# A change to a kernel

A Trainium2 kernel in Tile for eight cores. Each change is traced through the code before it is run; then its result is given, and at the end why.

## The inputs

From the reference program:

~~~python
kernel_name = 'mk_prb_d1_jaxref_r8_add70f'
~~~

The reference program's inputs, by name, type and shape, before any split over the cores:

~~~text
L0_attn_hidden_states: bfloat16 [4, 1024, 128]
L0_attn_W_q: bfloat16 [128, 128]
L0_attn_W_k: bfloat16 [128, 128]
L0_attn_W_v: bfloat16 [128, 128]
L0_attn_W_b: bfloat16 [128, 4]
L0_attn_conv_w_q: bfloat16 [128, 4]
L0_attn_conv_w_k: bfloat16 [128, 4]
L0_attn_conv_w_v: bfloat16 [128, 4]
L0_attn_fir_short_w: bfloat16 [4, 32, 3]
L0_attn_fir_long_w: bfloat16 [4, 32, 31]
L0_attn_W_fuse1: bfloat16 [512, 256]
L0_attn_b_fuse1: bfloat16 [256]
L0_attn_W_fuse2: bfloat16 [256, 16]
L0_attn_b_fuse2: bfloat16 [16]
L0_attn_others_log_tau: bfloat16 [4]
L0_attn_norm_w: bfloat16 [32]
L0_attn_W_o: bfloat16 [128, 128]
L0_ffn_Wgate: bfloat16 [128, 8]
L0_ffn_bgate: bfloat16 [8]
L0_ffn_W1: bfloat16 [8, 128, 256]
L0_ffn_b1: bfloat16 [8, 256]
L0_ffn_W2: bfloat16 [8, 128, 256]
L0_ffn_b2: bfloat16 [8, 256]
L0_ffn_Wg: bfloat16 [8, 256, 256]
L0_ffn_bg: bfloat16 [8, 256]
L0_ffn_Wl: bfloat16 [8, 256, 256]
L0_ffn_bl: bfloat16 [8, 256]
L0_ffn_W3: bfloat16 [8, 256, 128]
L0_ffn_b3: bfloat16 [8, 128]
~~~

## The kernel

This version passes the check below. Lines that stand in the diff are not repeated here, as marked.

~~~python
import numpy as np
import ml_dtypes
import concourse.bass as bass
import concourse.tile as tile
from concourse import mybir
from concourse.libnrt import PhysicalAddress
from concourse.replica_groups import get_dma_mask_from_physical, logical_to_physical_core_id
BF = mybir.dt.bfloat16
F32 = mybir.dt.float32
ALU = mybir.AluOpType
AF = mybir.ActivationFunctionType
AX = mybir.AxisListType
POOL = mybir.EngineType.Pool
X = "L0_attn_hidden_states"
LEVELS = (2, 4, 8, 16, 32, 64)
# ... lines 16 to 22 stand in the diff
    blocks = {}
    blocks["ident"] = (r == c) * 1.0
    low = (r == c + 1) & (c % 2 == 0)
    blocks["m2l"] = low * 1.0
    blocks["m2u"] = low.T * 1.0
    for b in LEVELS:
        same = (r // (2 * b)) == (c // (2 * b))
        blocks["mu%d" % b] = (same & ((r // b) % 2 == 0) & ((c // b) % 2 == 1)) * 1.0
    blocks["mA"] = (c >= r) * 1.0
    hb = (r // 32) == (c // 32)
    blocks["bo"] = hb * 1.0
    blocks["bo2"] = hb * 2.0
    blocks["bo32"] = hb / 32.0
    blocks["ones"] = np.ones((128, 128))
    blocks["zero"] = np.zeros((128, 128))
    names = list(blocks)
    arr = np.concatenate([blocks[n] for n in names], axis=1).astype(ml_dtypes.bfloat16)
    return names, np.ascontiguousarray(arr)
def _route(arm, rank):
    me = int(arm) % 128
    base = arm.logical - arm.logical % 8
    phys = logical_to_physical_core_id(base + rank, arm.node_id_4)
    pa = PhysicalAddress.from_phys(phys, node_id=arm.node_id_4)
    return dict(pid=pa.pnc, routing_id=pa.rid, dma_engine_mask=get_dma_mask_from_physical(me, phys))
def kernel(tc, ins, outs):
    nc = tc.nc
    V, S, G, PE, SP = nc.vector, nc.scalar, nc.gpsimd, nc.tensor, nc.sync
    I = {k[3:]: v for k, v in ins.items()}
    x = ins[X]
    out = outs[0]
# ... lines 53 to 59 stand in the diff
        cp = es.enter_context(tc.tile_pool(name="cp", bufs=1))
        wp = es.enter_context(tc.tile_pool(name="wp", bufs=2))
        psA = es.enter_context(tc.tile_pool(name="psA", bufs=4, space=bass.MemoryType.PSUM))
        psF = es.enter_context(tc.tile_pool(name="psF", bufs=3, space=bass.MemoryType.PSUM))
        psO = es.enter_context(tc.tile_pool(name="psO", bufs=1, space=bass.MemoryType.PSUM))
        dp = es.enter_context(tc.tile_pool(name="dp", bufs=1, space=bass.MemoryType.DRAM))
        def ct(name, shape, dt=BF):
# ... lines 67 to 97 stand in the diff
        SP.dma_start(out=wgate[:], in_=I["ffn_Wgate"][:, :])
        bgate = ct("bgate", [128, 8])
        SP.dma_start(out=bgate[:], in_=I["ffn_bgate"][:].partition_broadcast(128))
        fsw = ct("fsw", [128, 3])
# ... lines 102 to 111 stand in the diff
        Wl = ct("Wl", [128, 8, 2, 256])
        W3 = ct("W3", [128, 8, 2, 128])
        b3 = ct("b3", [8, 128])
        wf1 = ct("wf1", [128, 4, 256])
        wf2 = ct("wf2", [128, 2, 16])
        bf2 = ct("bf2", [128, 16])
# ... lines 118 to 183 stand in the diff
            V.tensor_mul(wf[:, i], wqkv[:, i, :].unsqueeze(1).to_broadcast([128, 4, 128]),
                         cw[:, i, :].rearrange("p (c j) -> p j c", j=4))
        kT = ct("kT", [128, N])
        qT = ct("qT", [128, N])
        vT = ct("vT", [128, 32 + N])
        for i, dst in ((1, kT[:]), (0, qT[:]), (2, vT[:, 32:])):
            p = pa()
            for j in range(4):
                PE.matmul(p[:], lhsT=wf[:, i, j], rhs=xnT[:, HALO - 3 + j:HALO - 3 + j + N], start=(j == 0), stop=(j == 3))
            S.activation(dst, p[:], AF.Silu)
        p = pa()
        for j in range(4):
            PE.matmul(p[:, 0:32], lhsT=wf[:, 2, j], rhs=xnT[:, HALO - 35 + j:HALO - 3 + j], start=(j == 0), stop=(j == 3))
        S.activation(vT[:, 0:32], p[:, 0:32], AF.Silu)
        wbr = ct("wbr", [128, 4, 32])
        V.tensor_copy(wbr[:], wb[:].unsqueeze(2).to_broadcast([128, 4, 32]))
        p = pa()
        PE.matmul(p[:], lhsT=wbr[:].rearrange("p h c -> p (h c)"), rhs=xo, start=True, stop=True)
        sb = ct("sb", [128, N])
        thb = ct("thb", [128, N], F32)
        S.activation(thb[:], p[:], AF.Tanh, scale=0.5)
        V.tensor_scalar(thb[:], thb[:], 1.0, 1e-18, ALU.add, ALU.max)
        S.activation(thb[:], thb[:], AF.Ln)
# ... lines 207 to 214 stand in the diff
        rk = ct("rk", [128, N])
        rq = ct("rq", [128, N])
        p = pa()
        PE.matmul(p[:], lhsT=C["bo2"], rhs=sqk[:], start=True, stop=True)
        tmp_rk = ct("tmp_rk", [128, N], F32)
        rsqrt(rk[:], p[:], 1, tmp_rk[:])
        V.tensor_mul(rk[:], rk[:], sb[:])
        V.tensor_mul(kp[:], kT[:], rk[:])
        p = pa()
# ... lines 224 to 233 stand in the diff
            return ap.unsqueeze(1).to_broadcast([128, 4, ap.shape[-1]])
        def halves(ap, b, which):
            return ap.rearrange("p t (n two b) -> p t n two b", two=2, b=b)[:, :, :, which, :]
# ... lines 237 to 242 stand in the diff
            for t in range(4):
# ... lines 244 to 256 stand in the diff
            for t in range(4):
                PE.transpose(p[:, t * 128:(t + 1) * 128], src[:, t * 128:(t + 1) * 128], ident)
# ... lines 259 to 317 stand in the diff
        for t in range(4):
            PE.matmul(p[:, t * 128:(t + 1) * 128], lhsT=Wn[:, t], rhs=Kt[:, t], start=True, stop=False)
            PE.matmul(p[:, t * 128:(t + 1) * 128], lhsT=ident, rhs=ident, start=False, stop=True)
        V.tensor_mul(Gt[:], p[:].rearrange("p (t j) -> p t j", t=4), bct(C["bo"]))
        p = pa()
        for t in range(4):
            PE.matmul(p[:, t * 128:(t + 1) * 128], lhsT=Kt[:, t], rhs=Ud[:, t], start=True, stop=True)
        V.tensor_mul(Nt[:], p[:].rearrange("p (t j) -> p t j", t=4), bct(C["bo"]))
        SPt = [None]
        xs = ct("SP1", [128, 256])
# ... lines 328 to 334 stand in the diff
            xs2 = ct("SP%d" % (t + 1), [128, 256])
            p = pa()
            PE.matmul(p[:, 0:w], lhsT=Gt[:, t], rhs=SPt[t][:, 0:w], start=True, stop=True)
            V.tensor_add(xs2[:, 0:128], p[:, 0:128], Nt[:, t])
            if t < 3:
                S.copy(xs2[:, 128:256], p[:, 128:256])
            SPt.append(xs2)
        Send = SPt[4][:, 0:128]
        for arm in tc.SwitchCoreId([POOL], n=128):
            rank = arm.logical % 8
            if rank % 2 == 0:
                r = _route(arm, rank + 1)
                ccm.remote_dma(recvS[:], Send, remote_sem=semS, **r)
            else:
                src = logical_to_physical_core_id(arm.logical - 1, arm.node_id_4)
                ne = bin(get_dma_mask_from_physical(src, int(arm) % 128)).count("1")
                ccm.wait_inc(semS, ne, acquire=[recvS[:]])
        qt = ct("qt", [128, N])
        p = pa()
        for t in range(4):
            for h in range(4):
# ... lines 356 to 362 stand in the diff
        S.copy(qp[:, 128:512], p[:, 128:512])
        pd = pa()
        PE.matmul(pd[:], lhsT=C["zero"], rhs=qn[:], start=True, stop=False, skip_group_check=True)
        for t in range(4):
            ts = slice(128 * t, 128 * t + 128)
            for h in range(4):
                PE.matmul(pd[32 * h:32 * h + 32, ts], lhsT=Ud[:, t, 32 * h:32 * h + 32], rhs=AT[:, h, t], start=False, stop=False, tile_position=(0, 32 * h), skip_group_check=True)
            if t:
                PE.matmul(pd[:, ts], lhsT=SPt[t][:, 0:128], rhs=qt[:, ts], start=False, stop=False, skip_group_check=True)
# ... lines 372 to 377 stand in the diff
            V.tensor_scalar(dg[:, j], ident, sc, None, ALU.mult)
        fl = ct("fl", [128, N])
        fs = ct("fs", [128, N])
        p = pf()
        for j in range(3):
            PE.matmul(p[:], lhsT=dg[:, 31 + j], rhs=vT[:, 32 - 2 + j:32 - 2 + j + N], start=(j == 0), stop=(j == 2))
        S.copy(fs[:], p[:])
        p = pf()
# ... lines 386 to 395 stand in the diff
            for k, r in enumerate((xo, fs[:], fl[:], dT[:])):
                PE.matmul(p[:], lhsT=wf1[:, k, f * 128:(f + 1) * 128], rhs=r, start=(k == 0), stop=(k == 3))
            S.activation(hid[:, f], p[:], AF.Gelu, bias=bT[:, 64 + f:65 + f])
        p = pa()
        for t in range(4):
            for f in range(2):
                PE.matmul(p[:, t * 16:(t + 1) * 16], lhsT=hid[:, f, t * 128:(t + 1) * 128], rhs=wf2[:, f], start=(f == 0), stop=(f == 1))
        lg = ct("lg", [128, 4, 4, 4], F32)
        V.tensor_add(lg[:].rearrange("p t h j -> p t (h j)"), p[:, 0:64].rearrange("p (t c) -> p t c", t=4), bct(bf2[:]))
        zt = ct("zt", [128, 16, 4], F32)
        lgv = lg[:].rearrange("p t h j -> p (t h) j")
        V.tensor_mul(zt[:, :, 0:3].rearrange("p (t h) j -> p t h j", t=4), lg[:, :, :, 0:3],
                     itau[:].unsqueeze(1).unsqueeze(3).to_broadcast([128, 4, 4, 3]))
        mx = ct("mx", [128, 16], F32)
        V.tensor_reduce(mx[:], zt[:, :, 0:3], axis=AX.X, op=ALU.max)
        V.tensor_tensor(zt[:, :, 0:3], zt[:, :, 0:3], mx[:].unsqueeze(2).to_broadcast([128, 16, 3]), ALU.subtract)
        V.tensor_copy(zt[:, :, 3:4], lgv[:, :, 3:4])
        th = ct("th", [128, 16, 4], F32)
        S.activation(th[:], zt[:], AF.Tanh, scale=0.5)
        den = ct("den", [128, 16, 3], F32)
        ex = ct("ex", [128, 16, 3], F32)
        V.tensor_scalar(den[:], th[:, :, 0:3], -1.0, 1.0, ALU.mult, ALU.add)
        V.reciprocal(den[:], den[:])
        V.scalar_tensor_tensor(ex[:], th[:, :, 0:3], 1.0, den[:], ALU.add, ALU.mult)
        sm = ct("sm", [128, 16], F32)
        V.tensor_reduce(sm[:], ex[:], axis=AX.X, op=ALU.add)
        pr = ct("pr", [128, 16], F32)
        V.tensor_scalar(pr[:], th[:, :, 3], 0.5, 0.5, ALU.mult, ALU.add)
        pv_ = ct("pv_", [128, 16], F32)
        V.tensor_scalar(pv_[:], pr[:], 0.09, 0.9, ALU.mult, ALU.add)
        V.tensor_mul(pv_[:], pv_[:], pr[:])
        wgt = ct("wgt", [128, 16], F32)
        V.tensor_scalar(wgt[:], pv_[:], -1.0, 1.0, ALU.mult, ALU.add)
        V.reciprocal(sm[:], sm[:])
        V.tensor_mul(wgt[:], wgt[:], sm[:])
        pp = ct("pp", [128, 16, 4])
        V.tensor_mul(pp[:, :, 0:3], ex[:], wgt[:].unsqueeze(2).to_broadcast([128, 16, 3]))
# ... lines 433 to 439 stand in the diff
            for t in range(4):
                PE.matmul(p[:, t * 128:(t + 1) * 128], lhsT=ppr[:, j, t].rearrange("p h c -> p (h c)"), rhs=ident, start=True, stop=True)
            V.tensor_mul(acc[:, j], src, p[:])
        o = ct("o", [128, N])
        V.tensor_add(acc[:, 0], acc[:, 0], acc[:, 1])
# ... lines 445 to 451 stand in the diff
        tmp_orn = ct("tmp_orn", [128, N], F32)
        rsqrt(orn[:], p[:], 0, tmp_orn[:])
        on = ct("on", [128, N])
        V.tensor_mul(on[:], o[:], orn[:])
        nwf = ct("nwf", [128, 1], F32)
# ... lines 457 to 538 stand in the diff
        for arm in tc.SwitchCoreId([POOL], n=128):
            rank = arm.logical % 8
            if rank:
                ccm.remote_dma(recv[:, rank, :], out_sb[:].rearrange("p t d -> p (t d)"), remote_sem=semO, **_route(arm, 0))
            else:
                tot = 0
                for r in range(1, 8):
                    src = logical_to_physical_core_id(arm.logical + r, arm.node_id_4)
                    tot += bin(get_dma_mask_from_physical(src, int(arm) % 128)).count("1")
                ccm.wait_inc(semO, tot, acquire=[recv[:]])
        of = out[:, :, :].rearrange("b s d -> (b s) d").rearrange("(r p t) d -> p r (t d)", r=8, t=4)
        SP.dma_start(out=of[:, 0, :], in_=out_sb[:].rearrange("p t d -> p (t d)"))
        SP.dma_start(out=of[:, 1:8, :], in_=recv[:, 1:8, :])
~~~

## The check

Each version is built for the chip and then run in the instruction-level simulator with its race detector on. The run must end, and the outputs must be finite and agree with the reference within bounds. A version can fail by a data race, a semaphore race, a deadlock, NaN or inf, wrong values, a read of memory that it has not written, or a refusal by the build. The simulator fills memory that was never written with NaN and refuses most reads of bytes that still belong to an earlier tile. Tile gives a tile its slot at its first write; tiles of one tag take their slots in the order in which the code first writes them, while other ready work may be reordered; a deadlock over slots is found when the kernel is built.

## Change 1, to the kernel above

~~~diff
--- before.py
+++ after.py
@@ -16,7 +16,7 @@
 HALO = 64
 N = 512
 def input_shard_spec():
-    return {X: (("core_a", "core_b"), None, None)}
+    return {X: (("core_a", "core_b"), "hbm", None)}
 def _consts():
     i = np.arange(128)
     r, c = i[:, None], i[None, :]
@@ -53,7 +53,6 @@
     names, arr = _consts()
     NCONST = arr.shape[1]
     cdram = nc.inline_tensor(arr, name="kconsts")
-    hdram = nc.inline_tensor(np.repeat(np.arange(2, dtype=np.float32)[:, None], 128, axis=1).reshape(256, 1), name="khalf")
     from contextlib import ExitStack
     es = ExitStack()
     with es:
@@ -67,31 +66,42 @@
             return cp.tile(shape, dt, name=name)
         def pa(dt=F32):
             return psA.tile([128, 512], dt, name="pa", tag="pa")
-        def pf():
-            return psF.tile([128, 512], F32, name="pf", tag="pf")
-        half = SP.partition_id() % 2
+        def py_():
+            return pa()[:, 0:256]
+        def pf(dt=F32):
+            return psF.tile([128, 512], dt, name="pf", tag="pf")
+        x_h = ct("x_h", [HALO, 128])
+        x_snd = ct("x_snd", [HALO, 128])
+        recvS = ct("recvS", [128, 128])
+        recv = ct("recv", [128, 8, 512])
+        out_sb = ct("out_sb", [128, 4, 128])
+        x_tm = ct("x_tm", [128, 4, 128])
+        SP.dma_start(out=x_tm[:], in_=x[0].rearrange("(p t) d -> p t d", t=4))
+        S.dma_start(out=x_snd[:], in_=x[0, 512 - HALO:512, :])
+        G.memset(x_h[:].bitcast(F32), 0.0)
+        G.memset(recvS[:].bitcast(F32), 0.0)
+        G.memset(recv[:, 0:3].bitcast(F32), 0.0)
+        V.memset(recv[:, 3:8].bitcast(F32), 0.0)
+        ccm = es.enter_context(tc.collective(replica_groups=[list(range(8))], shared_outs=[x_h[:], recvS[:], recv[:]], sems=3))
+        semH, semS, semO = ccm.sems
         epsb = ct("epsb", [128, 4], F32)
         for i, v in enumerate((1e-5, 2e-6, 1e-6, 0.0)):
             V.memset(epsb[:, i:i + 1], v)
+        S.preload_act_table_set("natural_log_exp_and_others")
         def rsqrt(dst, src, ei, tmp):
             n = src.shape[0]
             S.activation(tmp, src, AF.Ln, bias=epsb[0:n, ei:ei + 1])
-            S.activation(dst, tmp, AF.Exp, scale=-0.5)
-        x_tm = ct("x_tm", [128, 4, 128])
-        x_h = ct("x_h", [HALO, 128])
-        hmask = ct("hmask", [128, 1], F32)
-        SP.dma_start(out=x_tm[:], in_=x[0, bass.ds(half * 512, 512), :].rearrange("(p t) d -> p t d", t=4))
-        SP.dma_start(out=x_h[:], in_=x[0, 512 - HALO:512, :])
+            return S.activation(dst, tmp, AF.Exp, scale=-0.5)
         cb = ct("cb", [128, NCONST])
-        S.dma_start(out=cb[:], in_=cdram[:, :])
+        SP.dma_start(out=cb[:], in_=cdram[:, :])
         C = {n: cb[:, i * 128:(i + 1) * 128] for i, n in enumerate(names)}
-        SP.dma_start(out=hmask[:], in_=hdram[bass.ds(half * 128, 128), :])
         ident = C["ident"]
         wqkv = ct("wqkv", [128, 3, 128])
         cw = ct("cw", [128, 3, 512])
-        for i, (w, c) in enumerate((("attn_W_q", "attn_conv_w_q"), ("attn_W_k", "attn_conv_w_k"), ("attn_W_v", "attn_conv_w_v"))):
+        ld = ((0, "attn_W_q", "attn_conv_w_q"), (1, "attn_W_k", "attn_conv_w_k"), (2, "attn_W_v", "attn_conv_w_v"))
+        for i, w, c in (ld[1], ld[0], ld[2]):
             SP.dma_start(out=wqkv[:, i, :], in_=I[w][:, :])
-            S.dma_start(out=cw[:, i, :], in_=I[c][:, :].rearrange("c j -> (c j)").partition_broadcast(128))
+            G.dma_start(out=cw[:, i, :], in_=I[c][:, :].rearrange("c j -> (c j)").partition_broadcast(128))
         wb = ct("wb", [128, 4])
         SP.dma_start(out=wb[:], in_=I["attn_W_b"][:, :])
         wgate = ct("wgate", [128, 8])
@@ -102,10 +112,6 @@
         flw = ct("flw", [128, 31])
         SP.dma_start(out=fsw[:], in_=I["attn_fir_short_w"][:, :, :].rearrange("h c j -> (h c) j"))
         SP.dma_start(out=flw[:], in_=I["attn_fir_long_w"][:, :, :].rearrange("h c j -> (h c) j"))
-        brow = ct("brow", [66, 128])
-        for i, n in enumerate(("b1", "b2", "bg", "bl")):
-            SP.dma_start(out=brow[16 * i:16 * i + 16, :], in_=I["ffn_" + n][:, :].rearrange("e (k f) -> (e k) f", f=128))
-        SP.dma_start(out=brow[64:66, :], in_=I["attn_b_fuse1"][:].rearrange("(k f) -> k f", f=128))
         W1 = ct("W1", [128, 8, 256])
         W2 = ct("W2", [128, 8, 256])
         Wg = ct("Wg", [128, 8, 2, 256])
@@ -118,66 +124,62 @@
         ltau = ct("ltau", [128, 4])
         nw = ct("nw", [128, 1])
         wo = ct("wo", [128, 128])
+        brow = ct("brow", [66, 128])
         def load_ffn(lo, hi):
             SP.dma_start(out=W1[:, lo:hi], in_=I["ffn_W1"][lo:hi].rearrange("e h f -> h e f"))
             SP.dma_start(out=W2[:, lo:hi], in_=I["ffn_W2"][lo:hi].rearrange("e h f -> h e f"))
-            for e in range(lo, hi):
-                SP.dma_start(out=Wg[:, e], in_=I["ffn_Wg"][e].rearrange("(k h) f -> h k f", h=128))
-                SP.dma_start(out=Wl[:, e], in_=I["ffn_Wl"][e].rearrange("(k h) f -> h k f", h=128))
-                SP.dma_start(out=W3[:, e], in_=I["ffn_W3"][e].rearrange("(k h) f -> h k f", h=128))
-        load_ffn(0, 1)
-        SP.dma_start(out=b3[:], in_=I["ffn_b3"][:, :])
+            for Wt, n in ((Wg, "Wg"), (Wl, "Wl"), (W3, "W3")):
+                SP.dma_start(out=Wt[:, lo:hi].rearrange("h e k f -> h (e k) f"), in_=I["ffn_" + n][lo:hi].rearrange("e (k h) f -> h (e k) f", h=128))
+        for i, n in enumerate(("b1", "b2", "bg", "bl")):
+            SP.dma_start(out=brow[16 * i:16 * i + 16, :], in_=I["ffn_" + n][:, :].rearrange("e (k f) -> (e k) f", f=128))
+        SP.dma_start(out=brow[64:66, :], in_=I["attn_b_fuse1"][:].rearrange("(k f) -> k f", f=128))
+        SP.dma_start(out=ltau[:], in_=I["attn_others_log_tau"][:].partition_broadcast(128))
+        load_ffn(0, 2)
         SP.dma_start(out=wf1[:], in_=I["attn_W_fuse1"][:, :].rearrange("(k p) f -> p k f", p=128))
         SP.dma_start(out=wf2[:], in_=I["attn_W_fuse2"][:, :].rearrange("(k p) f -> p k f", p=128))
         SP.dma_start(out=bf2[:], in_=I["attn_b_fuse2"][:].partition_broadcast(128))
-        SP.dma_start(out=ltau[:], in_=I["attn_others_log_tau"][:].partition_broadcast(128))
+        load_ffn(2, 5)
         for h in range(4):
             SP.dma_start(out=nw[32 * h:32 * h + 32, :], in_=I["attn_norm_w"][:].rearrange("(c o) -> c o", o=1))
         SP.dma_start(out=wo[:], in_=I["attn_W_o"][:, :])
-        load_ffn(1, 4)
-        load_ffn(4, 8)
-        recvS = ct("recvS", [128, 128])
-        G.memset(recvS[:].bitcast(F32), 0.0)
-        recv = ct("recv", [128, 8, 512])
-        G.memset(recv[:].bitcast(F32), 0.0)
-        out_sb = ct("out_sb", [128, 4, 128])
-        ccm = es.enter_context(tc.collective(replica_groups=[list(range(8))], shared_outs=[recvS[:], recv[:]], sems=2))
-        semS, semO = ccm.sems
+        SP.dma_start(out=b3[:], in_=I["ffn_b3"][:, :])
+        load_ffn(5, 8)
+        for arm in tc.SwitchCoreId([POOL], n=128):
+            rank = arm.logical % 8
+            if rank % 2 == 0:
+                ccm.remote_dma(x_h[:], x_snd[:], remote_sem=semH, **_route(arm, rank + 1))
+            else:
+                src = logical_to_physical_core_id(arm.logical - 1, arm.node_id_4)
+                ne = bin(get_dma_mask_from_physical(src, int(arm) % 128)).count("1")
+                ccm.wait_inc(semH, ne, acquire=[x_h[:]])
         Uo = ct("Uo", [128, 6, 4, 4, 128])
         G.memset(Uo[:].bitcast(F32), 0.0)
         Yb = ct("Yb", [128, 5, 4, 4, 128])
         G.memset(Yb[:].bitcast(F32), 0.0)
-        itau = ct("itau", [128, 4], F32)
-        S.activation(itau[:], ltau[:], AF.Exp, scale=-1.0)
         st = ct("st", [128, 5, 6], F32)
         mv = ct("mv", [128, 5, 2], F32)
         rstd = ct("rstd", [128, 5], F32)
-        V.bn_stats(st[0:HALO, 4], x_h[:])
-        V.bn_aggr(mv[0:HALO, 4], st[0:HALO, 4])
         for t in range(4):
             V.bn_stats(st[:, t], x_tm[:, t, :])
             V.bn_aggr(mv[:, t], st[:, t])
         lnv = ct("lnv", [128, 5], F32)
         rsqrt(rstd[:, 0:4], mv[:, 0:4, 1], 0, lnv[:, 0:4])
+        xn = ct("xn", [128, 5, 128])
+        for t in range(4):
+            V.tensor_scalar(xn[:, t], x_tm[:, t, :], mv[:, t, 0:1], rstd[:, t:t + 1], ALU.subtract, ALU.mult)
+        V.bn_stats(st[0:HALO, 4], x_h[:])
+        V.bn_aggr(mv[0:HALO, 4], st[0:HALO, 4])
         rsqrt(rstd[0:HALO, 4:5], mv[0:HALO, 4:5, 1], 0, lnv[0:HALO, 4:5])
-        V.tensor_mul(rstd[0:HALO, 4:5], rstd[0:HALO, 4:5], hmask[0:HALO, :])
-        xn = ct("xn", [128, 5, 128])
         V.tensor_scalar(xn[0:HALO, 4], x_h[:], mv[0:HALO, 4, 0:1], rstd[0:HALO, 4:5], ALU.subtract, ALU.mult)
-        for t in range(4):
-            V.tensor_scalar(xn[:, t], x_tm[:, t, :], mv[:, t, 0:1], rstd[:, t:t + 1], ALU.subtract, ALU.mult)
         xnT = ct("xnT", [128, HALO + N])
         xT = ct("xT", [128, N])
+        pn = pa(BF)
+        for t in range(4):
+            PE.transpose(pn[:, t * 128:(t + 1) * 128], xn[:, t], ident)
+        V.tensor_copy(xnT[:, HALO:].rearrange("d (p t) -> d t p", t=4), pn[:].rearrange("d (t p) -> d t p", t=4))
         ph = pa(BF)
         PE.transpose(ph[:, 0:HALO], xn[0:HALO, 4], ident[0:HALO, 0:HALO])
         V.tensor_copy(xnT[:, 0:HALO], ph[:, 0:HALO])
-        pn = pa(BF)
-        for t in range(4):
-            PE.transpose(pn[:, t * 128:(t + 1) * 128], xn[:, t], ident)
-        V.tensor_copy(xnT[:, HALO:].rearrange("d (p t) -> d t p", t=4), pn[:].rearrange("d (t p) -> d t p", t=4))
-        px = pa(BF)
-        for t in range(4):
-            PE.transpose(px[:, t * 128:(t + 1) * 128], x_tm[:, t], ident)
-        S.copy(xT[:].rearrange("d (p t) -> d t p", t=4), px[:].rearrange("d (t p) -> d t p", t=4))
         xo = xnT[:, HALO:]
         wf = ct("wf", [128, 3, 4, 128])
         for i in (1, 0, 2):
@@ -207,8 +209,8 @@
         S.activation(sb[:], thb[:], AF.Exp, scale=0.5)
         sqk = ct("sqk", [128, N])
         sqq = ct("sqq", [128, N])
-        G.tensor_mul(sqk[:], kT[:], kT[:])
-        G.tensor_mul(sqq[:], qT[:], qT[:])
+        V.tensor_mul(sqk[:], kT[:], kT[:])
+        V.tensor_mul(sqq[:], qT[:], qT[:])
         kp = ct("kp", [128, N])
         qn = ct("qn", [128, N])
         vp = ct("vp", [128, N])
@@ -224,10 +226,17 @@
         PE.matmul(p[:], lhsT=C["bo"], rhs=sqq[:], start=True, stop=True)
         tmp_rq = ct("tmp_rq", [128, N], F32)
         rsqrt(rq[:], p[:], 2, tmp_rq[:])
+        itau = ct("itau", [128, 4], F32)
+        last_exp = S.activation(itau[:], ltau[:], AF.Exp, scale=-1.0)
         V.tensor_mul(qn[:], qT[:], rq[:])
         V.tensor_mul(vp[:], vT[:, 32:], sb[:])
-        T = ct("T", [128, 4, 4, 128])
-        TT = ct("TT", [128, 4, 4, 128])
+        TTT = ct("TTT", [128, 4, 1152])
+        def Tv(h, w):
+            return TTT[:, h, 512 * w:512 * w + 512].rearrange("p (t j) -> p t j", t=4)
+        def upd(h, b):
+            q = 512 + b
+            v = TTT[:, h, 0:2 * q].rearrange("p (w q) -> p w q", w=2)[:, :, 0:512]
+            return v.rearrange("p w (n two b) -> p w n two b", two=2, b=b)[:, :, :, 0, :]
         nM = ct("nM", [128, 4, 4, 128])
         AT = ct("AT", [128, 4, 4, 128])
         def bct(ap):
@@ -237,6 +246,8 @@
         def mask_half(ap, b, which):
             m = ap.rearrange("p (n two b) -> p n two b", two=2, b=b)[:, :, which, :]
             return m.unsqueeze(1).to_broadcast([128, 4, 128 // (2 * b), b])
+        i2 = names.index("m2l")
+        m2lu = cb[:, i2 * 128:(i2 + 2) * 128]
         for h in range(4):
             hs = slice(32 * h, 32 * h + 32)
             p = pa()
@@ -244,13 +255,17 @@
                 ts = slice(128 * t, 128 * t + 128)
                 PE.matmul(p[:, ts], lhsT=kp[hs, ts], rhs=kp[hs, ts], start=True, stop=True)
             S.activation(nM[:, h].rearrange("p t j -> p (t j)"), p[:], AF.Copy, scale=-1.0)
-            G.tensor_mul(T[:, h], nM[:, h], bct(C["m2l"]))
-            G.tensor_add(T[:, h], T[:, h], bct(ident))
-            G.tensor_mul(TT[:, h], nM[:, h], bct(C["m2u"]))
-            G.tensor_add(TT[:, h], TT[:, h], bct(ident))
-            for li, b in enumerate(LEVELS):
-                eng = V if li < 2 else G
-                eng.tensor_mul(halves(Uo[:, li, h], b, 1), halves(nM[:, h], b, 1), mask_half(C["mu%d" % b], b, 1))
+            V.tensor_mul(TTT[:, h, 0:1024].rearrange("p (w t j) -> p w t j", w=2, t=4),
+                         nM[:, h].unsqueeze(1).to_broadcast([128, 2, 4, 128]),
+                         m2lu.rearrange("p (w j) -> p w j", w=2).unsqueeze(2).to_broadcast([128, 2, 4, 128]))
+            V.tensor_add(TTT[:, h, 0:1024].rearrange("p (n j) -> p n j", n=8), TTT[:, h, 0:1024].rearrange("p (n j) -> p n j", n=8),
+                         ident.unsqueeze(1).to_broadcast([128, 8, 128]))
+            for li, b in enumerate(LEVELS[:3]):
+                V.tensor_mul(halves(Uo[:, li, h], b, 1), halves(nM[:, h], b, 1), mask_half(C["mu%d" % b], b, 1))
+        for li, b in enumerate(LEVELS):
+            if li >= 3:
+                for h in range(4):
+                    G.tensor_mul(halves(Uo[:, li, h], b, 1), halves(nM[:, h], b, 1), mask_half(C["mu%d" % b], b, 1))
         B = ct("B", [128, 4, 4, 64])
         for src, o in ((kp, 32), (vp, 0)):
             p = pa(BF)
@@ -259,59 +274,57 @@
             S.copy(B[:, :, :, o:o + 32], p[:].rearrange("p (t h d) -> p t h d", t=4, h=4))
         Kt = ct("Kt", [128, 4, 128])
         G.tensor_copy(Kt[:].rearrange("p t (h d) -> p t h d", h=4), B[:, :, :, 32:64])
+        def two(ap, b, which):
+            return ap.rearrange("p (n two b) -> p n two b", two=2, b=b)[:, :, which, :]
         for li, b in enumerate(LEVELS[:5]):
             last = b == 32
             for h in range(4):
-                py = pa()
-                yv = py[:, 0:256].rearrange("p (t n b) -> p t n b", t=4, b=b)
+                py = py_()
+                yv = py[:].rearrange("p (t n b) -> p t n b", t=4, b=b)
                 for t in range(4):
-                    PE.matmul(yv[:, t], lhsT=Uo[:, li, h, t], rhs=T[:, h, t].rearrange("p (n two b) -> p n two b", two=2, b=b)[:, :, 0, :], start=True, stop=True)
+                    PE.matmul(yv[:, t], lhsT=Uo[:, li, h, t], rhs=two(Tv(h, 0)[:, t], b, 0), start=True, stop=True)
                 Y = Yb[:, li, h]
                 S.copy(halves(Y, b, 0), yv)
-                if not last:
-                    px_ = pa()
-                    xv = px_[:, 0:256].rearrange("p (t n b) -> p t n b", t=4, b=b)
-                    for t in range(4):
-                        PE.matmul(xv[:, t], lhsT=TT[:, h, t], rhs=Y[:, t].rearrange("p (n two b) -> p n two b", two=2, b=b)[:, :, 0, :], start=True, stop=True)
                 pz = pa()
-                zv = pz[:, 0:256].rearrange("p (t n b) -> p t n b", t=4, b=b)
+                pv = pz[:].rearrange("p (w t n b) -> p w t n b", w=2, t=4, b=b)
                 for t in range(4):
-                    PE.matmul(zv[:, t], lhsT=Y[:, t], rhs=TT[:, h, t].rearrange("p (n two b) -> p n two b", two=2, b=b)[:, :, 1, :], start=True, stop=True)
-                if not last:
-                    V.tensor_add(halves(T[:, h], b, 0), halves(T[:, h], b, 0), xv)
-                V.tensor_add(halves(TT[:, h], b, 1), halves(TT[:, h], b, 1), zv)
-        for h in range(4):
-            hs = slice(32 * h, 32 * h + 32)
-            p = pa()
-            for t in range(4):
-                ts = slice(128 * t, 128 * t + 128)
-                PE.matmul(p[:, ts], lhsT=kp[hs, ts], rhs=qn[hs, ts], start=True, stop=True)
-            V.tensor_mul(AT[:, h], p[:].rearrange("p (t j) -> p t j", t=4), bct(C["mA"]))
+                    if not last:
+                        PE.matmul(pv[:, 0, t], lhsT=Tv(h, 1)[:, t], rhs=two(Y[:, t], b, 0), start=True, stop=True)
+                    PE.matmul(pv[:, 1, t], lhsT=Y[:, t], rhs=two(Tv(h, 1)[:, t], b, 1), start=True, stop=True)
+                if last:
+                    V.tensor_add(halves(Tv(h, 1), b, 1), halves(Tv(h, 1), b, 1), pv[:, 1])
+                else:
+                    u = upd(h, b)
+                    V.tensor_add(u, u, pz[:].rearrange("p (w n b) -> p w n b", w=2, b=b))
         Ysb = ct("Ysb", [128, 4, 4, 64])
         R = ct("R", [128, 4, 4, 64])
         Ud = ct("Ud", [128, 4, 128])
         Wn = ct("Wn", [128, 4, 128])
-        for tp in range(2):
-            t0 = 2 * tp
-            py = pa()
-            pv = py[:].rearrange("p (t h d) -> p t h d", t=2, h=4)
-            for t in range(2):
-                for h in range(4):
-                    PE.matmul(pv[:, t, h], lhsT=TT[:, h, t0 + t], rhs=B[:, t0 + t, h], start=True, stop=True)
-            S.copy(Ysb[:, t0:t0 + 2], pv)
+        for h in range(4):
+            hs = slice(32 * h, 32 * h + 32)
+            py = py_()
+            pv = py[:].rearrange("p (t d) -> p t d", t=4)
+            for t in range(4):
+                PE.matmul(pv[:, t], lhsT=Tv(h, 1)[:, t], rhs=B[:, t, h], start=True, stop=True)
+            S.copy(Ysb[:, h], pv)
             pz = pa()
-            zv = pz[:].rearrange("p (t h d) -> p t h d", t=2, h=4)
-            for t in range(2):
-                for h in range(4):
-                    PE.matmul(zv[:, t, h], lhsT=Uo[:, 5, h, t0 + t], rhs=Ysb[:, t0 + t, h], start=True, stop=True)
-            V.tensor_add(R[:, t0:t0 + 2], B[:, t0:t0 + 2], zv)
+            zv = pz[:, 0:256].rearrange("p (t d) -> p t d", t=4)
+            for t in range(4):
+                PE.matmul(zv[:, t], lhsT=Uo[:, 5, h, t], rhs=Ysb[:, h, t], start=True, stop=True)
+            V.tensor_add(R[:, h], B[:, :, h], zv)
             pu = pa()
-            uv = pu[:].rearrange("p (t h d) -> p t h d", t=2, h=4)
-            for t in range(2):
-                for h in range(4):
-                    PE.matmul(uv[:, t, h], lhsT=TT[:, h, t0 + t], rhs=R[:, t0 + t, h], start=True, stop=True)
-            V.tensor_copy(Ud[:, t0:t0 + 2].rearrange("p t (h d) -> p t h d", h=4), uv[:, :, :, 0:32])
-            S.activation(Wn[:, t0:t0 + 2].rearrange("p t (h d) -> p t h d", h=4), uv[:, :, :, 32:64], AF.Copy, scale=-1.0)
+            uv = pu[:, 0:256].rearrange("p (t d) -> p t d", t=4)
+            for t in range(4):
+                PE.matmul(uv[:, t], lhsT=Tv(h, 1)[:, t], rhs=R[:, h, t], start=True, stop=True)
+            V.tensor_copy(Ud[:, :, hs], uv[:, :, 0:32])
+            S.activation(Wn[:, :, hs], uv[:, :, 32:64], AF.Copy, scale=-1.0)
+        for h in range(4):
+            hs = slice(32 * h, 32 * h + 32)
+            p = pa()
+            for t in range(4):
+                ts = slice(128 * t, 128 * t + 128)
+                PE.matmul(p[:, ts], lhsT=kp[hs, ts], rhs=qn[hs, ts], start=True, stop=True)
+            V.tensor_mul(AT[:, h], p[:].rearrange("p (t j) -> p t j", t=4), bct(C["mA"]))
         Gt = ct("Gt", [128, 4, 128])
         Nt = ct("Nt", [128, 4, 128])
         p = pa()
@@ -328,7 +341,7 @@
         p = pa()
         PE.matmul(p[:, 0:128], lhsT=Gt[:, 0], rhs=ident, start=True, stop=True)
         S.copy(xs[:, 128:256], p[:, 0:128])
-        G.tensor_copy(xs[:, 0:128], Nt[:, 0])
+        V.tensor_copy(xs[:, 0:128], Nt[:, 0])
         SPt.append(xs)
         for t in range(1, 4):
             w = 256 if t < 3 else 128
@@ -356,7 +369,7 @@
                 PE.matmul(p[32 * h:32 * h + 32, t * 128:(t + 1) * 128], lhsT=Wn[:, t, 32 * h:32 * h + 32], rhs=AT[:, h, t], start=True, stop=True, tile_position=(0, 32 * h))
         V.tensor_add(qt[:], qn[:], p[:])
         qp = ct("qp", [128, N])
-        G.tensor_copy(qp[:, 0:128], qt[:, 0:128])
+        V.tensor_copy(qp[:, 0:128], qt[:, 0:128])
         p = pa()
         for t in range(1, 4):
             PE.matmul(p[:, t * 128:(t + 1) * 128], lhsT=SPt[t][:, 128:256], rhs=qt[:, t * 128:(t + 1) * 128], start=True, stop=True)
@@ -372,6 +385,59 @@
         PE.matmul(pd[:], lhsT=recvS[:], rhs=qp[:], start=False, stop=True, skip_group_check=True)
         dT = ct("dT", [128, N])
         S.activation(dT[:], pd[:], AF.Copy, scale=float(2.0 ** -0.5))
+        bT = ct("bT", [128, 66], F32)
+        p = pf(BF)
+        PE.transpose(p[:, 0:66], brow[:], ident[0:66, 0:66])
+        V.tensor_copy(bT[:], p[:, 0:66])
+        po = psO.tile([128, 512], F32, name="po", tag="po")
+        PE.matmul(po[:], lhsT=C["zero"], rhs=xo, start=True, stop=False, skip_group_check=True)
+        def tok(ap, t):
+            return ap.rearrange("c (p t) -> c t p", t=4)[:, t, :]
+        px = pf(BF)
+        for t in range(4):
+            PE.transpose(px[:, t * 128:(t + 1) * 128], x_tm[:, t], ident)
+        S.copy(xT[:].rearrange("d (p t) -> d t p", t=4), px[:].rearrange("d (t p) -> d t p", t=4))
+        p = pf()
+        for t in range(4):
+            PE.matmul(p[:, t * 8:(t + 1) * 8], lhsT=tok(xT[:], t), rhs=wgate[:], start=True, stop=True)
+        p2 = pf()
+        PE.matmul(p2[:, 0:8], lhsT=C["ones"], rhs=wgate[:], start=True, stop=True)
+        csg = ct("csg", [128, 8], F32)
+        V.tensor_copy(csg[:], p2[:, 0:8])
+        bgf = ct("bgf", [128, 8], F32)
+        V.tensor_copy(bgf[:], bgate[:])
+        gt = ct("gt", [128, 4, 8], F32)
+        V.tensor_mul(gt[:], csg[:].unsqueeze(1).to_broadcast([128, 4, 8]), mv[:, 0:4, 0:1].to_broadcast([128, 4, 8]))
+        V.tensor_tensor(gt[:], p[:, 0:32].rearrange("p (t e) -> p t e", t=4), gt[:], ALU.subtract)
+        V.tensor_mul(gt[:], gt[:], rstd[:, 0:4].unsqueeze(2).to_broadcast([128, 4, 8]))
+        V.tensor_add(gt[:], gt[:], bgf[:].unsqueeze(1).to_broadcast([128, 4, 8]))
+        m8 = ct("m8", [128, 4, 8], F32)
+        for t in range(4):
+            V.max(m8[:, t], gt[:, t])
+        dd = ct("dd", [128, 4], F32)
+        V.tensor_tensor(dd[:], m8[:, :, 0], m8[:, :, 1], ALU.subtract)
+        S.activation(dd[:], dd[:], AF.Tanh, scale=0.5)
+        w2 = ct("w2", [128, 4], F32)
+        V.tensor_scalar(w2[:], dd[:], -0.5, 0.5, ALU.mult, ALU.add)
+        g1 = ct("g1", [128, 4, 8], F32)
+        g2 = ct("g2", [128, 4, 8], F32)
+        V.tensor_tensor(g1[:], gt[:], m8[:, :, 0:1].to_broadcast([128, 4, 8]), ALU.is_ge)
+        V.tensor_tensor(g2[:], gt[:], m8[:, :, 1:2].to_broadcast([128, 4, 8]), ALU.is_ge)
+        V.tensor_mul(g1[:], g1[:], dd[:].unsqueeze(2).to_broadcast([128, 4, 8]))
+        V.tensor_mul(g2[:], g2[:], w2[:].unsqueeze(2).to_broadcast([128, 4, 8]))
+        comb = ct("comb", [128, 4, 8])
+        V.tensor_add(comb[:], g1[:], g2[:])
+        combT = ct("combT", [8, N])
+        p = pf(BF)
+        for t in range(4):
+            PE.transpose(p[0:8, t * 128:(t + 1) * 128], comb[:, t], ident)
+        V.tensor_copy(combT[:].rearrange("e (p t) -> e t p", t=4), p[0:8, :].rearrange("e (t p) -> e t p", t=4))
+        cdr = dp.tile([8, N], BF, name="cdr")
+        SP.dma_start(out=cdr[:, :], in_=combT[:])
+        cbc = ct("cbc", [128, 8, N])
+        SP.dma_start(out=cbc[:], in_=cdr[:, :].partition_broadcast(128))
+        for t in range(4):
+            PE.matmul(po[:, t * 128:(t + 1) * 128], lhsT=tok(combT[:], t), rhs=b3[:], start=False, stop=False, skip_group_check=True)
         dg = ct("dg", [128, 34, 128])
         for j in range(34):
             sc = flw[:, j:j + 1] if j < 31 else fsw[:, j - 31:j - 30]
@@ -386,10 +452,6 @@
         for j in range(31):
             PE.matmul(p[:], lhsT=dg[:, j], rhs=vT[:, 2 + j:2 + j + N], start=(j == 0), stop=(j == 30))
         S.copy(fl[:], p[:])
-        bT = ct("bT", [128, 66], F32)
-        p = pa(BF)
-        PE.transpose(p[:, 0:66], brow[:], ident[0:66, 0:66])
-        V.tensor_copy(bT[:], p[:, 0:66])
         hid = ct("hid", [128, 2, N])
         for f in range(2):
             p = pa()
@@ -433,7 +495,7 @@
         V.tensor_copy(pp[:, :, 3], pv_[:])
         ppr = ct("ppr", [128, 4, 4, 4, 32])
         for j in range(4):
-            G.tensor_copy(ppr[:, j].rearrange("p t h c -> p (t h) c"), pp[:, :, j].unsqueeze(2).to_broadcast([128, 16, 32]))
+            V.tensor_copy(ppr[:, j].rearrange("p t h c -> p (t h) c"), pp[:, :, j].unsqueeze(2).to_broadcast([128, 16, 32]))
         acc = ct("acc", [128, 4, N])
         for j, src in enumerate((fs[:], fl[:], dT[:], vT[:, 32:])):
             p = pa()
@@ -445,7 +507,7 @@
         V.tensor_add(acc[:, 2], acc[:, 2], acc[:, 3])
         V.tensor_add(o[:], acc[:, 0], acc[:, 2])
         osq = ct("osq", [128, N])
-        G.tensor_mul(osq[:], o[:], o[:])
+        V.tensor_mul(osq[:], o[:], o[:])
         p = pa()
         PE.matmul(p[:], lhsT=C["bo32"], rhs=osq[:], start=True, stop=True)
         orn = ct("orn", [128, N])
@@ -457,82 +519,38 @@
         V.tensor_copy(nwf[:], nw[:])
         won = ct("won", [128, 128])
         V.tensor_scalar(won[:], wo[:], nwf[:], None, ALU.mult)
-        po = psO.tile([128, 512], F32, name="po", tag="po")
-        PE.matmul(po[:], lhsT=C["zero"], rhs=xo, start=True, stop=False, skip_group_check=True)
-        def tok(ap, t):
-            return ap.rearrange("c (p t) -> c t p", t=4)[:, t, :]
-        p = pa()
-        for t in range(4):
-            PE.matmul(p[:, t * 8:(t + 1) * 8], lhsT=tok(xT[:], t), rhs=wgate[:], start=True, stop=True)
-        p2 = pa()
-        PE.matmul(p2[:, 0:8], lhsT=C["ones"], rhs=wgate[:], start=True, stop=True)
-        csg = ct("csg", [128, 8], F32)
-        V.tensor_copy(csg[:], p2[:, 0:8])
-        bgf = ct("bgf", [128, 8], F32)
-        V.tensor_copy(bgf[:], bgate[:])
-        gt = ct("gt", [128, 4, 8], F32)
-        V.tensor_mul(gt[:], csg[:].unsqueeze(1).to_broadcast([128, 4, 8]), mv[:, 0:4, 0:1].to_broadcast([128, 4, 8]))
-        V.tensor_tensor(gt[:], p[:, 0:32].rearrange("p (t e) -> p t e", t=4), gt[:], ALU.subtract)
-        V.tensor_mul(gt[:], gt[:], rstd[:, 0:4].unsqueeze(2).to_broadcast([128, 4, 8]))
-        V.tensor_add(gt[:], gt[:], bgf[:].unsqueeze(1).to_broadcast([128, 4, 8]))
-        m8 = ct("m8", [128, 4, 8], F32)
-        for t in range(4):
-            V.max(m8[:, t], gt[:, t])
-        dd = ct("dd", [128, 4], F32)
-        V.tensor_tensor(dd[:], m8[:, :, 0], m8[:, :, 1], ALU.subtract)
-        S.activation(dd[:], dd[:], AF.Tanh, scale=0.5)
-        w2 = ct("w2", [128, 4], F32)
-        V.tensor_scalar(w2[:], dd[:], -0.5, 0.5, ALU.mult, ALU.add)
-        g1 = ct("g1", [128, 4, 8], F32)
-        g2 = ct("g2", [128, 4, 8], F32)
-        V.tensor_tensor(g1[:], gt[:], m8[:, :, 0:1].to_broadcast([128, 4, 8]), ALU.is_ge)
-        V.tensor_tensor(g2[:], gt[:], m8[:, :, 1:2].to_broadcast([128, 4, 8]), ALU.is_ge)
-        V.tensor_mul(g1[:], g1[:], dd[:].unsqueeze(2).to_broadcast([128, 4, 8]))
-        V.tensor_mul(g2[:], g2[:], w2[:].unsqueeze(2).to_broadcast([128, 4, 8]))
-        comb = ct("comb", [128, 4, 8])
-        V.tensor_add(comb[:], g1[:], g2[:])
-        combT = ct("combT", [8, N])
-        p = pa(BF)
-        for t in range(4):
-            PE.transpose(p[0:8, t * 128:(t + 1) * 128], comb[:, t], ident)
-        V.tensor_copy(combT[:].rearrange("e (p t) -> e t p", t=4), p[0:8, :].rearrange("e (t p) -> e t p", t=4))
-        cdr = dp.tile([8, N], BF, name="cdr")
-        S.dma_start(out=cdr[:, :], in_=combT[:])
-        cbc = ct("cbc", [128, 8, N])
-        S.dma_start(out=cbc[:], in_=cdr[:, :].partition_broadcast(128))
-        for t in range(4):
-            PE.matmul(po[:, t * 128:(t + 1) * 128], lhsT=tok(combT[:], t), rhs=b3[:], start=False, stop=False, skip_group_check=True)
         def bias(i, e, f):
             c = 16 * i + 2 * e + f
             return bT[:, c:c + 1]
-        for e in range(8):
-            z = wp.tile([128, 2, N], BF, name="z")
-            oo = wp.tile([128, 2, N], BF, name="oo")
-            for f in range(2):
-                fsl = slice(f * 128, (f + 1) * 128)
-                p1 = pf()
-                PE.matmul(p1[:], lhsT=W1[:, e, fsl], rhs=xo, start=True, stop=True)
-                x1 = wp.tile([128, N], BF, name="x1")
-                S.activation(x1[:], p1[:], AF.Identity, bias=bias(0, e, f))
-                p2 = pf()
-                PE.matmul(p2[:], lhsT=W2[:, e, fsl], rhs=xo, start=True, stop=True)
-                V.scalar_tensor_tensor(z[:, f], p2[:], bias(1, e, f), x1[:], ALU.add, ALU.mult)
-            for f in range(2):
-                fsl = slice(f * 128, (f + 1) * 128)
-                p1 = pf()
-                for k in range(2):
-                    PE.matmul(p1[:], lhsT=Wg[:, e, k, fsl], rhs=z[:, k], start=(k == 0), stop=(k == 1))
-                sg = wp.tile([128, N], BF, name="sg")
-                S.activation(sg[:], p1[:], AF.Silu, bias=bias(2, e, f))
-                sc = wp.tile([128, N], BF, name="sc")
-                G.tensor_mul(sc[:], sg[:], cbc[:, e])
-                p2 = pf()
-                for k in range(2):
-                    PE.matmul(p2[:], lhsT=Wl[:, e, k, fsl], rhs=z[:, k], start=(k == 0), stop=(k == 1))
-                V.scalar_tensor_tensor(oo[:, f], p2[:], bias(3, e, f), sc[:], ALU.add, ALU.mult)
-            for t in range(4):
+        with tc.issue_after(last_exp.ins):
+            for e in range(8):
+                z = wp.tile([128, 2, N], BF, name="z")
+                oo = wp.tile([128, 2, N], BF, name="oo")
                 for f in range(2):
-                    PE.matmul(po[:, t * 128:(t + 1) * 128], lhsT=tok(oo[:, f], t), rhs=W3[:, e, f], start=False, stop=False, skip_group_check=True)
+                    fsl = slice(f * 128, (f + 1) * 128)
+                    p1 = pf()
+                    PE.matmul(p1[:], lhsT=W1[:, e, fsl], rhs=xo, start=True, stop=True)
+                    x1 = wp.tile([128, N], BF, name="x1")
+                    S.activation(x1[:], p1[:], AF.Identity, bias=bias(0, e, f))
+                    p2 = pf()
+                    PE.matmul(p2[:], lhsT=W2[:, e, fsl], rhs=xo, start=True, stop=True)
+                    V.scalar_tensor_tensor(z[:, f], p2[:], bias(1, e, f), x1[:], ALU.add, ALU.mult)
+                for f in range(2):
+                    fsl = slice(f * 128, (f + 1) * 128)
+                    p1 = pf()
+                    for k in range(2):
+                        PE.matmul(p1[:], lhsT=Wg[:, e, k, fsl], rhs=z[:, k], start=(k == 0), stop=(k == 1))
+                    sg = wp.tile([128, N], BF, name="sg")
+                    S.activation(sg[:], p1[:], AF.Silu, bias=bias(2, e, f))
+                    sc = wp.tile([128, N], BF, name="sc")
+                    G.tensor_mul(sc[:], sg[:], cbc[:, e])
+                    p2 = pf()
+                    for k in range(2):
+                        PE.matmul(p2[:], lhsT=Wl[:, e, k, fsl], rhs=z[:, k], start=(k == 0), stop=(k == 1))
+                    V.scalar_tensor_tensor(oo[:, f], p2[:], bias(3, e, f), sc[:], ALU.add, ALU.mult)
+                for t in range(4):
+                    for f in range(2):
+                        PE.matmul(po[:, t * 128:(t + 1) * 128], lhsT=tok(oo[:, f], t), rhs=W3[:, e, f], start=False, stop=False, skip_group_check=True)
         for t in range(4):
             PE.matmul(po[:, t * 128:(t + 1) * 128], lhsT=tok(on[:], t), rhs=won[:], start=False, stop=(t == 3), skip_group_check=True)
         V.tensor_add(out_sb[:].rearrange("p t d -> p (t d)"), x_tm[:].rearrange("p t d -> p (t d)"), po[:])
~~~

### Trace

1. Inventory in diff order.
   - Shard spec: the second dim of `x` becomes `"hbm"`. `khalf` goes.
   - New `py_`; `pf` takes a dtype. `x_h`, `recvS`, `recv`, `out_sb` and `x_tm` move up; `x_snd` is new. The collective has three shared outs and `sems=3`.
   - Table preload added, `hmask` removed. `cb` loads from SP, `cw` from Pool.
   - `brow` and expert weight loads are regrouped (0-2, 2-5, 5-8). New halo exchange on `semH`.
   - The main tiles normalise before the halo. `xT` moves later, to tag `pf`.
   - Squares go to Vector. `itau` moves and its activation is named `last_exp`.
   - `T`/`TT` become `TTT [128,4,1152]`, with one merged update per level.
   - `Ysb`/`R` are indexed head first. `AT` moves behind them.
   - `bT`, the gate, `combT`, `cbc` and the opening of `po` move before the FIRs. Several Pool ops go to Vector.
   - The expert loop is wrapped in `issue_after`.

2. Input slices. Formerly each core saw 1024 rows and took `half * 512`. Now `x[0]` viewed by `(p t)` with t=4 against `x_tm [128,4,128]` needs 512 rows, which is half. `x_snd` reads rows 448..511, the 64 rows before the odd core's half. The old code cut the same rows for `x_h`. That "hbm" is the innermost axis of the mesh is not printed; it agrees with the old `partition_id() % 2` over a shared pair.

3. Even ranks receive no halo. Is `x_h` read unwritten there? `G.memset(x_h[:].bitcast(F32), 0.0)` writes 64 x 64 fp32 words, all 256 bytes per partition. Mean is 0, variance 0, rstd = exp(-0.5 ln 1e-5), about 316, and `xn` = (0-0)*316 = 0. The old `hmask` produced the same zero, so its removal changes nothing.

4. Odd ranks: could the remote write land before the local memset? `x_h` is in `shared_outs` of the collective opened after the memset, the form already carrying `recvS`. The reader follows `ccm.wait_inc(semH, ne, acquire=[x_h[:]])`, then `bn_stats(st[0:HALO, 4], x_h[:])` later in the code, so it depends on the acquire. `ne` counts the mask bits of source rank-1 toward this core, and the sender's `_route(arm, rank + 1)` builds the same mask. Each of the three semaphores has one use: H, S, O. Rank 0 as receiver of O gets nothing on H or S.

5. Does a wait cycle arise between cores? Even: send H, later send S. Odd: wait H, later wait S. Even never waits for odd data before the final exchange. Rank 0 waits on O, which comes from ranks 1..7 after their own H and S. Acyclic. The `recv` fill is split 0:3 and 3:8, so all eight rows are written; the final store reads 1:8.

6. Weight loads. `Wg[:, lo:hi]` merged to `(e k)`: SBUF strides are e=512, k=256, so they merge. DRAM: e = 256F, k = 128F, likewise. W3 has F=128 and the same 2:1 ratio. Experts 0,1 / 2,3,4 / 5,6,7 are covered. `brow` is written before the `bT` transpose: 4 x 16 rows plus 2 is 66.

7. `TTT` masks. `names` starts ident, m2l, m2u, so `i2`=1 and `m2lu` is columns 128..383, adjacent. The product has shape [128,2,4,128] on all three operands: three free dims. The ident add over n=8 covers 1024 columns. w=0 is T, w=1 is TT, as `Tv` reads them.

8. Merged update: does w=1 address the odd blocks of TT?
   - b=2: q=514, slice 0:1028. w=1 starts at 514, that is TT column 2, step 4: blocks with which=1. Last block starts 514+508=1022 and ends at 1024.
   - b=8: start 520, last 520+496=1016, ends 1024.
   - b=16: q=528, slice end 1056, within 1152; last 528+480=1008, ends 1024.
   
   w=0 gives which=0 blocks of T from 0. The padding columns past 1024 are never touched by the final pattern. PSUM side: `pz` as (w n b) has n=256/b; `u` has 512/(2b), equal. `pv` (w t n b) flattens t and n in the same order. For b=32 only `pv[:, 1]` is written and only that is read.

9. Order in the level: the old code computed xv from TT and zv from TT before either add; the new one also finishes all eight matmuls before the add. Y comes from old T. Values are equal. The matmuls open and close each on disjoint 64-column strips of one bank; the Trainium skill's PSUM page says `first_mm` clears bits and not data, so strips already finished remain.

10. `py_()` returns a 256-column access pattern of a `pa` tile; `py[:]` slices it again. Width 4 x 64 = 256 fits both uses, and the tile's accessors are still recorded.

11. Solve. `pv[:, t]` is [128,64], `B[:, t, h]` is [128,64]. `Ysb[:, h]` is [128,4,64], same as `pv`. `R[:, h] = B[:, :, h] + zv`: all [128,4,64]. `Ud[:, :, hs]` is [128,4,32] against `uv[:, :, 0:32]`. Four heads fill all 128 columns of `Ud` and `Wn` before `Kt`/`Ud` products. `Uo[:, 5, h]` is filled by the Pool loop (li 3, 4, 5). `AT` is written before `qt`.

12. PSUM slots: 4 + 3 + 1 = 8 banks. `pf` order: bT, px, gate p, p2, combT, fs, fl, experts. At most p and p2 have to be live together, which leaves a third slot, and combT needs only those two. No `pf` tile waits for a later one. `pd` stays open until the `recvS` matmul while no later tile in `pa` is needed for it. bf16 transposes write bf16 tiles with even unit-step runs (64, 66 and 128), the safe form.

13. `po` is opened with zero x `xo` early; later matmuls use start=False in its private bank, so no other group clears it. `b3` is loaded earlier; `combT` precedes its use. `bT` precedes the `hid` bias. `mv`, `rstd`, `xT`, `wgate` precede the gate. `cdr` write then read on SP: the queue does not order these two DMAs, but the tracked DRAM tile dependency adds the semaphore.

14. `issue_after(last_exp.ins)`: could the edge close a cycle? `last_exp` needs only `ltau`, loaded by SP, and nothing from the experts. The edge is from expert activations back to an earlier activation; no cycle.

15. Operand legality. Pool's compute now keeps only SBUF ops, and its `cw` DMAs do not cast. Moved squares and copies on Vector read SBUF. Space: `TTT` 9216 against 8192, `x_snd` +256; growth is small.

16. Weighing. No printed line yields a fault. The riskiest new access is the peer's write into `x_h`, closed by the `shared_outs` entry after the memset and by `acquire=[x_h[:]]`; next is the shifted `upd` view, closed by the arithmetic of step 8. What remains open is the "hbm" axis name and the preload helper. The forecast is a pass.

Verdict before the run: it passes the check (chance of passing: 80 in 100).

### Result

The version passed the check.

## Why change 1 passed

A near version read memory that it had not written, or went out of bounds:

~~~text
concourse.bass_interp.WorkerFailure: Worker process crashed during simulation: 2 (exit code 1), 3 (exit code 1), 4 (exit code 1), 5 (exit code 1), 6 (exit code 1), 7 (exit code 1), 8 (exit code 1)
Worker 2 raised RuntimeError: Attempt to read data for sbuf tensor recv_114 (id: 9) accessed memory that's uninitialized
(The other workers' errors are in this exception's `raised`, and on stderr.)
~~~

From that version to this one:

~~~diff
--- before.py
+++ after.py
@@ -81,4 +81,6 @@
         G.memset(x_h[:].bitcast(F32), 0.0)
         G.memset(recvS[:].bitcast(F32), 0.0)
+        G.memset(recv[:, 0:3].bitcast(F32), 0.0)
+        V.memset(recv[:, 3:8].bitcast(F32), 0.0)
         ccm = es.enter_context(tc.collective(replica_groups=[list(range(8))], shared_outs=[x_h[:], recvS[:], recv[:]], sems=3))
         semH, semS, semO = ccm.sems
~~~

Every core executes `SP.dma_start(out=of[:, 1:8, :], in_=recv[:, 1:8, :])`, because the store stands outside the `SwitchCoreId` arms. Remote data reaches `recv` on rank 0 only: each other rank sends with `_route(arm, 0)`. Ranks 1 to 7 therefore store bytes that no peer writes, and only a local fill makes them defined.

The change deletes `G.memset(recv[:].bitcast(F32), 0.0)`, which did this in the passing kernel. It replaces it with `G.memset(recv[:, 0:3].bitcast(F32), 0.0)` and `V.memset(recv[:, 3:8].bitcast(F32), 0.0)`. Rows 0..2 and 3..7 make all eight, so the store's seven rows are covered.

The near version differs only by lacking those two lines. Its message names `recv_114` as uninitialized and lists workers 2 to 8. Those seven likely are ranks 1 to 7, with worker 1 being rank 0, whose seven rows arrive from the peers. The rule, that a version can fail by a read of memory that it has not written, comes from the check and the message.

On rank 0 the fills must not overwrite arriving rows. They are traced before `tc.collective(...)` lists `recv[:]` in `shared_outs`. The announced count on `semO` holds rank 0's later read of `recv[:]`, since `wait_inc` binds later accesses of its acquired buffer. What stale bytes the near version would store on a chip was not run.

The trace in hindsight. The forecast was right. Step 5 holds the deciding fact, "so all eight rows are written; the final store reads 1:8", and 3 + 5 rows recount to 8. It does not say that ranks 1 to 7 receive nothing and depend on that fill. Step 16 then names the write into `x_h` as riskiest, while the near version fails on `recv`.

Step 5 is false in "Odd: wait H, later wait S": by default `wait_inc` executes nothing, and later accesses of `x_h` and `recvS` wait. The absence of a cycle still stands.

Steps 2 and 16 rested on the unprinted meaning of the "hbm" axis, and step 16 left the preload helper open. The pass settles both for the simulator.

To carry over. When a change moves or splits the fill of a buffer that peers write on one rank only, list which ranks read it outside the rank arms, and check that the local fills cover every row they read on the ranks that receive nothing.
